# A change to a kernel

A Trainium2 kernel in raw Bass. Each change is traced through the code before it is run; then its result is given, and at the end why.

## The inputs

From the reference program:

~~~python
kernel_name = 'mk_adj_ffn_d1_adj_256_28a5c7'
~~~

The reference program's inputs, by name, type and shape:

~~~text
x: float32 [128, 128, 256]
adj: float32 [128, 128, 128]
L0_gnn_epsilon: float32 []
L0_gnn_W1: float32 [256, 1024]
L0_gnn_b1: float32 [1024]
L0_gnn_rms_weight: float32 [1024]
L0_gnn_W2: float32 [1024, 256]
L0_gnn_b2: float32 [256]
L0_ffn_router_w: float32 [8, 256]
L0_ffn_w1: float32 [8, 256, 256]
L0_ffn_b1: float32 [8, 256]
L0_ffn_w2: float32 [8, 256, 256]
L0_ffn_b2: float32 [8, 256]
~~~

## The kernel

This version passes the check below. Parts that the changes do not touch are left out, as marked.

~~~python
from contextlib import ExitStack
import concourse.bass as bass
from concourse import mybir
F32 = mybir.dt.float32
F32R = mybir.dt.float32r
U32 = mybir.dt.uint32
ALU = mybir.AluOpType
ACT = mybir.ActivationFunctionType
AX_X = mybir.AxisListType.X
P = 128
LN_EPS = 1e-5
RMS_EPS = 1e-6
def _events(NJ, NE, NT):
    ev = {}
    ev["bank"] = ([("logits", "moe")] + [(f"h{j}", "gnn") for j in range(NJ)]
                  + [("adjT", "next"), ("ss", "gnn"), ("rms", "gnn"),
                     ("combT", "moe"), ("b2_0", "moe"), ("b2_1", "moe"), ("agg0", "next"), ("agg1", "next"),
                     ("xT0", "gnn"), ("xT1", "gnn")])
    ev["hidden"] = [(f"{e}_{f}", "moe") for e in range(NE) for f in range(2)]
    ev["expert"] = [(f"{e}_{y}", "moe") for e in range(NE) for y in range(2)]
# ... lines 21 to 27 stand in the diff
    ev["hi"] = [("xn", "next"), ("adjT", "next"), ("agg0", "next"), ("agg1", "next"),
                ("xT0", "gnn"), ("xT1", "gnn")]
    ev["ln"] = ([(f"a_st{t}", "next") for t in range(NT)] + [(f"a_ag{t}", "next") for t in range(NT)]
# ... lines 31 to 41 stand in the diff
    ev["silu"] = [(f"{j}", "gnn") for j in range(NJ)]
    ev["act_lo"] = [(f"{j}", "gnn") for j in range(NJ)]
    ev["x2"] = [("0", "gnn"), ("1", "gnn")]
    ev["b2"] = [("0", "moe"), ("1", "moe")]
    ev["acc"] = [(f"{e}_{y}", "moe") for e in range(NE) for y in range(2)]
# ... lines 47 to 52 left out
def gnn_moe_kernel(nc, x, adj, eps, W1, b1, rms_w, W2, b2, router_w, w1, eb1, w2, eb2, out):
    NB, N, D = x.shape
    H = W1.shape[1]
    NE = router_w.shape[0]
    GB = 4
    T = GB * N
    NG = NB // GB
    NT = T // P
    KC = D // P
# ... lines 62 to 67 stand in the diff
        names = [n for n, _ in EV[sem]]
        where = names.index(what)
        part = EV[sem][where][1]
        if part not in parts(i):
# ... lines 72 to 77 left out
    class Step:
        def __init__(self, n, k=None):
            self.n, self.k = n, k
        def back(self, d):
            return Step(self.n - d, self.k)
        def at(self, f):
            if self.k is None:
                return f(self.n)
            slope = f(self.n + 2) - f(self.n)
            assert f(self.n + 4) - f(self.n + 2) == slope
            return f(self.n) + self.k * slope
        def has(self, part):
            return part in parts(self.n)
    with ExitStack() as ctx:
        def sb(name, shape, dt=F32):
            return ctx.enter_context(nc.sbuf_tensor(name, shape, dt))
        W1_hi, W1_lo = sb("W1_hi", [P, KC, H], F32R), sb("W1_lo", [P, KC, H], F32R)
# ... lines 95 to 113 stand in the diff
        acc = sb("acc", [P, 2, NT, D])
        xn = sb("xn", [P, NT, D])
        xn_hi, xn_lo = sb("xn_hi", [P, GB, D], F32R), sb("xn_lo", [P, GB, D], F32R)
        adjT_hi, adjT_lo = sb("adjT_hi", [P, GB, N], F32R), sb("adjT_lo", [P, GB, N], F32R)
        agg_hi, agg_lo = sb("agg_hi", [P, KC, T], F32R), sb("agg_lo", [P, KC, T], F32R)
        h = sb("h", [P, NJ, T])
        sq = sb("sq", [P, 2, T])
# ... lines 121 to 126 stand in the diff
        gelu_hi, gelu_lo = sb("gelu_hi", [P, 2, KC, T], F32R), sb("gelu_lo", [P, 2, KC, T], F32R)
        stats = sb("stats", [P, 2, NT, 6])
        mean_var = sb("mean_var", [P, 2, NT, 2])
        var_eps = sb("var_eps", [P, 2, NT])
# ... lines 131 to 136 stand in the diff
        expd = sb("expd", [P, NT, NE])
        rsum = sb("rsum", [P, 2, NT])
        prob = sb("prob", [P, NT, NE])
# ... lines 140 to 148 left out
        def bank(name):
            return ctx.enter_context(nc.psum_tensor(name, [P, 512], F32))
        A = [bank("A0"), bank("A1")]
        O = [bank("O0"), bank("O1")]
        HB = [bank("H0"), bank("H1")]
        Y = [bank("Y0"), bank("Y1")]
        BANK_OF = {"logits": 0, **{f"h{j}": (j + 1) % 2 for j in range(NJ)}, "ss": 1, "combT": 0,
                   "adjT": 0, "rms": 1, "b2_0": 0, "b2_1": 0, "agg0": 0, "agg1": 1, "xT0": 0, "xT1": 1}
        S = {name: ctx.enter_context(nc.semaphore(f"s_{name}")) for name in EV}
        s_x = [ctx.enter_context(nc.semaphore(f"s_x{p}")) for p in range(2)]
        s_adj = ctx.enter_context(nc.semaphore("s_adj_in"))
# ... lines 160 to 170 stand in the diff
            if it.k is None and v <= 0:
                return
            assert it.k is not None or v > 0
            assert count(sem, what, it.n) > 0, (sem, what, it.n)
            eng.wait_ge(S[sem], v)
        def wait_alone(eng, sem, what, it):
            wait(eng, sem, what, it)
# ... lines 178 to 201 stand in the diff
            def load_x(it, g, p):
                sp.dma_start(x_in[:, p, :, :], x[bass.ds(g * GB, GB), :, :].rearrange("b n d -> n b d")).then_inc(s_x[p], 16)
            def load_adj(it, g):
                sp.dma_start(adj_in[:, :, :], adj[bass.ds(g * GB, GB), :, :].rearrange("b n m -> n b m")).then_inc(s_adj, 16)
            def store(it, g, p):
# ... lines 207 to 227 stand in the diff
                wait(sp, "x2", "1", it)
                load_x(it, g, p)
                if it.has("moe"):
                    store(it, g - 3, 1 - p)
            body(Step(0), 2, 0)
# ... lines 233 to 241 left out
        def _(pool):
            pool.memset(ident[:, :], 0.0).then_inc(s_const, 1)
            pool.memset(ones[:, :], 1.0).then_inc(s_const, 1)
            pool.memset(neg_half[:, :], -0.5).then_inc(s_const, 1)
            pool.memset(e_base[:, :, :], 2.718281828459045).then_inc(s_const, 1)
            pool.iota(expert_no[:, :], [[1, NE]], base=0, channel_multiplier=0,
                      allow_small_or_imprecise_dtypes=True).then_inc(s_const, 1)
# ... lines 249 to 265 stand in the diff
                p = it.n % 2
                def gelu_low(e):
                    for f in range(2):
                        wait(pool, "gelu_hi", f"{e}_{f}", it)
# ... lines 270 to 315 left out
                if gnn:
                    wait(pool, "ln", f"b_x{NT - 1}", it)
                    pool.tensor_tensor(acc[:, p, :, :], acc[:, p, :, :], xn[:, :, :], ALU.add).then_inc(S["acc0"], 1)
# ... lines 319 to 330 stand in the diff
                def gelus(e):
                    for f in range(2):
                        wait(act, "hidden", f"{e}_{f}", it)
                        if e >= 1:
                            wait(act, "gelu_lo", f"{e - 1}_{f}", it)
                        elif prev.has("moe"):
                            wait(act, "gelu_lo", f"{NE - 1}_{f}", prev)
                        act.activation(gelu[:, f, :], HB[f][:, :], ACT.Gelu,
                                       bias=eb1_col[:, e, f:f + 1]).then_inc(S["gelu"], 1)
                def gelu_high(e):
                    for f in range(2):
# ... lines 342 to 344 left out
                        elif prev.has("moe"):
                            wait(act, "expert", f"{NE + e - 2}_1", prev)
                        act.activation(gelu_hi[:, e % 2, f, :], gelu[:, f, :], ACT.Copy).then_inc(S["gelu_hi"], 1)
                def hidden_rows(j):
                    wait(act, "bank", f"h{j}", it)
# ... lines 350 to 361 stand in the diff
                            wait(act, "sumsq", f"{j - 2}", it)
                        elif prev.has("gnn"):
                            wait(act, "sumsq", f"{NJ - 2 + j}", prev)
                        act.activation(sq[:, j % 2, :], h[:, j, :], ACT.Square).then_inc(S["sq"], 1)
                def tanhs(a, b):
                    for j in range(a, b):
# ... lines 368 to 372 left out
                        act.activation(tanh[:, j % 2, :], h[:, j, :], ACT.Tanh).then_inc(S["tanh"], 1)
                def silu_high(a, b):
                    for j in range(a, b):
                        wait(act, "silu", f"{j}", it)
                        if j >= 2:
                            wait(act, "w2", f"{j - 2}", it)
# ... lines 379 to 423 stand in the diff
                if gnn:
                    tanhs(0, 4)
                if moe:
                    gelus(4)
                if gnn:
                    silu_high(0, 2)
# ... lines 430 to 449 stand in the diff
                    for c in range(KC):
                        wait(act, "bank", f"agg{c}", it)
                        act.activation(agg_hi[:, c, :], A[BANK_OF[f"agg{c}"]][:, :], ACT.Copy).then_inc(S["hi"], 1)
                if moe:
                    gelu_high(7)
                if gnn:
# ... lines 456 to 476 stand in the diff
                moe, gnn, nxt = it.has("moe"), it.has("gnn"), it.has("next")
                p = it.n % 2
                q = 1 - p
                def norm_stats(which, part, src):
                    for t in range(NT):
                        dve.bn_stats(stats[:, part, t, :], src[:, t, :]).then_inc(S["ln"], 1)
# ... lines 483 to 486 left out
                    dve.tensor_scalar(var_eps[:, part, :], mean_var[:, part, :, 1], LN_EPS, None,
                                      ALU.add).then_inc(S["ln"], 1)
                def norm_apply(which, part, src):
                    wait(dve, "pow", which, it)
                    for t in range(NT):
                        dve.tensor_scalar(xn[:, t, :], src[:, t, :], mean_var[:, part, t, 0:1], rstd[:, part, t:t + 1],
# ... lines 493 to 500 stand in the diff
                        wait(dve, "pow", "exp", prev)
                    dve.tensor_tensor(shifted[:, :, :], logit[:, :, :], top_logit[:, :].unsqueeze(2).broadcast_to([P, NT, NE]),
                                      ALU.subtract).then_inc(S["router"], 1)
                def router_weights():
                    wait(dve, "pow", "exp", it)
                    dve.tensor_reduce(rsum[:, 0, :], expd[:, :, :], AX_X, ALU.add).then_inc(S["router"], 1)
# ... lines 507 to 518 left out
                    dve.tensor_copy(top_at_f[:, :, :], top_at[:, :, 0:2]).then_inc(S["router"], 1)
                    dve.tensor_tensor(pair[:, 0, :], top[:, :, 0], top[:, :, 1], ALU.add).then_inc(S["router"], 1)
                    wait(dve, "router", "pair", it)
                    dve.tensor_scalar(pair[:, 1, :], pair[:, 0, :], 1e-12, None, ALU.max).then_inc(S["router"], 1)
# ... lines 523 to 538 left out
                    dve.tensor_tensor(comb[:, :, :], wmask[:, 0, :, :], wmask[:, 1, :, :], ALU.add).then_inc(S["router"], 1)
                def expert_sum(e):
                    if e == 0:
                        wait(dve, "router", "comb", it)
                        wait(dve, "acc0", "xn2", prev)
                    else:
                        wait(dve, "acc", f"{e - 1}_1", it)
                    if e in (4, 5):
                        wait(dve, "b2", f"{e - 4}", it)
                    for y in range(2):
                        wait(dve, "expert", f"{e}_{y}", it)
                        for t in range(2):
                            tt = 2 * y + t
                            last = dve.scalar_tensor_tensor(out=acc[:, q, tt, :], in0=Y[y][:, t * D:(t + 1) * D],
                                                            scalar=comb[:, tt, e:e + 1], in1=acc[:, q, tt, :],
                                                            op0=ALU.mult, op1=ALU.add)
                        last.then_inc(S["acc"], 1)
# ... lines 556 to 562 stand in the diff
                    for j in range(a, b):
                        wait(dve, "tanh", f"{j}", it)
                        dve.scalar_tensor_tensor(out=h[:, j, :], in0=tanh[:, j % 2, :], scalar=1.0, in1=h[:, j, :],
                                                 op0=ALU.add, op1=ALU.mult).then_inc(S["silu"], 1)
                def silu_low(a, b):
                    for j in range(a, b):
                        wait(dve, "act_hi", f"{j}", it)
                        dve.tensor_tensor(act_lo[:, j % 2, :], h[:, j, :], act_hi[:, j % 2, :].bitcast(F32),
                                          ALU.subtract).then_inc(S["act_lo"], 1)
                def add_b2(y):
                    wait(dve, "bank", f"b2_{y}", it)
                    wait(dve, "acc", f"{3 + y}_1", it)
                    a = acc[:, q, 2 * y:2 * y + 2, :].rearrange("p t d -> p (t d)")
                    dve.tensor_tensor(a, A[BANK_OF[f"b2_{y}"]][:, :], a, ALU.add).then_inc(S["b2"], 1)
# ... lines 577 to 594 stand in the diff
                    wait(dve, "bank", "adjT", it)
# ... lines 596 to 644 stand in the diff
                if gnn:
                    wait(dve, "w2", f"{NJ - 1}", it)
                    wait(dve, "xb", "x", prev)
# ... lines 648 to 658 left out
                if gnn:
                    norm_apply("b", 1, acc[:, p])
                if moe:
                    expert_sum(6)
                if gnn:
                    for c in range(KC):
# ... lines 665 to 676 stand in the diff
                return pe.matmul(dst, lo, m_hi, start=False, stop=stop, skip_group_check=True)
            def body(it):
                prev = it.back(1)
                moe, gnn, nxt = it.has("moe"), it.has("gnn"), it.has("next")
                def expert_hidden(e):
                    for f in range(2):
# ... lines 683 to 688 left out
                        for c in range(KC):
                            fs = slice(f * P, (f + 1) * P)
                            mm = three(HB[f][:, :], w1_hi[:, e, c, fs], w1_lo[:, e, c, fs], xT_hi[:, c, :], xT_lo[:, c, :],
                                       c == 0, c == KC - 1)
                        mm.then_inc(S["hidden"], 1)
                def expert_out(e):
                    for f in range(2):
                        wait(pe, "gelu_lo", f"{e}_{f}", it)
                    for y in range(2):
                        if e >= 1:
                            wait(pe, "acc", f"{e - 1}_{y}", it)
                        elif prev.has("moe"):
                            wait(pe, "acc", f"{NE - 1}_{y}", prev)
                        for t in range(2):
                            ts = slice((2 * y + t) * P, (2 * y + t + 1) * P)
                            for f in range(2):
                                mm = three(Y[y][:, t * D:(t + 1) * D], gelu_hi[:, e % 2, f, ts], gelu_lo[:, e % 2, f, ts],
                                           w2_hi[:, e, f, :], w2_lo[:, e, f, :], f == 0, f == 1)
                        mm.then_inc(S["expert"], 1)
                def hidden_rows(j):
                    if j == 0:
                        wait(pe, "lo", "xT1", prev)
                        wait(pe, "lo", "agg1", prev)
                        if it.n == 0:
                            pe.wait_ge(s_wlo, 1)
                    elif j == 1:
                        if moe:
                            wait(pe, "router", "copy", it)
# ... lines 717 to 723 stand in the diff
                                   c == 0, c == KC - 1)
                    mm.then_inc(S["bank"], 1)
                def logits():
# ... lines 727 to 740 stand in the diff
                    mm.then_inc(S["bank"], 1)
                def comb_transposed():
                    wait(pe, "router", "comb", it)
# ... lines 744 to 750 stand in the diff
                        mm = pe.matmul(A[0][0:NE, t * P:(t + 1) * P], comb[:, t, :], ident[:, :], start=True, stop=True)
                    mm.then_inc(S["bank"], 1)
# ... lines 753 to 759 stand in the diff
                def rms_rows():
                    wait(pe, "rms", "diag", it)
                    pe.matmul(A[1][:, :], ones[:, :], sumsq[:, :], start=True,
                              stop=True).then_inc(S["bank"], 1)
                def b2_rows(y):
# ... lines 765 to 768 left out
                    for t in range(2):
                        tt = 2 * y + t
                        mm = pe.matmul(A[0][:, t * D:(t + 1) * D], combT[:, tt * P:(tt + 1) * P], eb2_sb[:, :], start=True, stop=True)
                    mm.then_inc(S["bank"], 1)
                def project(j):
                    wait(pe, "act_lo", f"{j}", it)
                    if j == 0:
# ... lines 776 to 782 stand in the diff
                            mm = three(O[y][:, t * D:(t + 1) * D], act_hi[:, j % 2, ts], act_lo[:, j % 2, ts],
                                       W2_hi[:, j, :], W2_lo[:, j, :], j == 0 and t == 0, j == NJ - 1)
                    mm.then_inc(S["w2"], 1)
                def aggregate():
                    wait(pe, "lo", "xn", it)
                    wait(pe, "lo", "adjT", it)
                    for c in range(KC):
# ... lines 790 to 795 left out
                        for b in range(GB):
                            mm = three(A[c][:, b * P:(b + 1) * P], xn_hi[:, b, cs], xn_lo[:, b, cs], adjT_hi[:, b, :], adjT_lo[:, b, :],
                                       True, True)
                        mm.then_inc(S["bank"], 1)
                def tokens_transposed():
                    for c in range(KC):
# ... lines 802 to 810 left out
                        for t in range(NT):
                            mm = pe.transpose(A[c][:, t * P:(t + 1) * P], xn[:, t, c * P:(c + 1) * P], ident[:, :])
                        mm.then_inc(S["bank"], 1)
# ... lines 814 to 820 stand in the diff
                        hidden_rows(j)
                if moe:
                    expert_hidden(1)
                if gnn:
                    for j in range(NJ // 2, NJ):
                        hidden_rows(j)
                if moe:
                    expert_out(0)
# ... lines 829 to 838 stand in the diff
                if moe:
                    expert_out(2)
# ... lines 841 to 877 left out
def kernel(**inputs):
# ... lines 879 to 884 left out
    for name in _INS:
# ... lines 886 to 889 left out
        args.append(nc.dram_tensor(f"in_{name}_dram", a.shape, _mybir.dt.from_np(a.dtype), kind="ExternalInput").ap())
    for i, (shape, dtype) in enumerate(_OUTS):
        dt = _mybir.dt.from_np(_np.dtype(dtype))
        args.append(nc.dram_tensor(f"out_{i}_dram", shape, dt, kind="ExternalOutput").ap())
# ... lines 894 to 897 left out
~~~

## The check

Each version is built for the chip and then run in the instruction-level simulator with its race detector on. The run must end, and the outputs must be finite and agree with the reference within bounds. A version can fail by a data race, a semaphore race, a deadlock, NaN or inf, wrong values, a read of memory that it has not written, or a refusal by the build. The simulator fills memory that was never written with NaN and refuses most reads of bytes that still belong to an earlier tile.

## Change 1, to the kernel above

~~~diff
--- before.py
+++ after.py
@@ -21,7 +21,7 @@
     ev["w2"] = [(f"{j}", "gnn") for j in range(NJ)]
     ev["gelu"] = [(f"{e}_{f}", "moe") for e in range(NE) for f in range(2)]
     ev["gelu_hi"] = [(f"{e}_{f}", "moe") for e in range(NE) for f in range(2)]
-    ev["h"] = [(f"{j}", "gnn") for j in range(NJ)]
+    ev["h_even"] = [(f"{j}", "gnn") for j in range(0, NJ, 2)]
     ev["sq"] = [(f"{j}", "gnn") for j in range(NJ)]
     ev["tanh"] = [(f"{j}", "gnn") for j in range(NJ)]
     ev["act_hi"] = [(f"{j}", "gnn") for j in range(NJ)]
@@ -31,11 +31,12 @@
                 + [("a_var", "next")] + [(f"a_x{t}", "next") for t in range(NT)]
                 + [(f"b_st{t}", "gnn") for t in range(NT)] + [(f"b_ag{t}", "gnn") for t in range(NT)]
                 + [("b_var", "gnn")] + [(f"b_x{t}", "gnn") for t in range(NT)])
-    ev["router"] = ([(n, "moe") for n in ["copy", "max", "shift", "sum", "rsum", "prob"]]
+    ev["router"] = ([(n, "moe") for n in ["copy", "parts", "max", "shift", "sum", "rsum", "prob"]]
                     + [(f"top{t}", "moe") for t in range(NT)] + [(f"idx{t}", "moe") for t in range(NT)]
                     + [(n, "moe") for n in ["cast", "pair", "floor", "rpair", "w", "m0", "m1", "c0", "c1", "comb", "combT"]])
     ev["lo"] = [("xn", "next"), ("adjT", "next"), ("agg0", "next"), ("agg1", "next"),
                 ("xT0", "gnn"), ("xT1", "gnn")]
+    ev["h_odd"] = [(f"{j}", "gnn") for j in range(1, NJ, 2)]
     ev["adj"] = [("epsI", "next")]
     ev["rms"] = [("ms", "gnn"), ("diag", "gnn")]
     ev["y"] = [(f"{j}", "gnn") for j in range(NJ)]
@@ -62,6 +63,7 @@
     NJ = H // P
     assert (N, D, T, KC) == (P, 256, 512, 2)
     EV = _events(NJ, NE, NT)
+    H_SEM = ["h_even", "h_odd"]
     def parts(i):
         return [n for n, on in (("next", -1 <= i < NG - 1), ("gnn", 0 <= i < NG), ("moe", 1 <= i <= NG)) if on]
     def count(sem, what, i):
@@ -95,19 +97,21 @@
         W2_hi, W2_lo = sb("W2_hi", [P, NJ, D], F32R), sb("W2_lo", [P, NJ, D], F32R)
         w1_hi, w1_lo = sb("w1_hi", [P, NE, KC, D], F32R), sb("w1_lo", [P, NE, KC, D], F32R)
         w2_hi, w2_lo = sb("w2_hi", [P, NE, KC, D], F32R), sb("w2_lo", [P, NE, KC, D], F32R)
-        wr = sb("wr", [P, KC, NE])
-        wr_hi, wr_lo = sb("wr_hi", [P, KC, NE], F32R), sb("wr_lo", [P, KC, NE], F32R)
+        wr_split = sb("wr_split", [P, KC, 2, NE], F32R)
         ident = sb("ident", [P, P])
         ones = sb("ones", [P, P])
         neg_half = sb("neg_half", [P, NT])
         e_base = sb("e_base", [P, NT, NE])
         expert_no = sb("expert_no", [P, NE])
         eps_col = sb("eps_col", [P, 1])
-        b1_col = sb("b1_col", [P, NJ])
-        rms_w_col = sb("rms_w_col", [P, NJ])
+        ROWS = 2 * NJ + 2 * KC * NE
+        cols = sb("cols", [P, ROWS])
+        b1_col = cols[:, 0:NJ]
+        rms_w_col = cols[:, NJ:2 * NJ]
+        eb1_col = cols[:, 2 * NJ:2 * NJ + KC * NE].rearrange("p (e k) -> p e k", k=KC)
+        wr = cols[:, 2 * NJ + KC * NE:ROWS].rearrange("p (k e) -> p k e", k=KC)
         half_w = sb("half_w", [P, NJ])
         b2_row = sb("b2_row", [P, D])
-        eb1_col = sb("eb1_col", [P, NE, KC])
         eb2_sb = sb("eb2_sb", [NE, D])
         x_in = sb("x_in", [P, 2, GB, D])
         adj_in = sb("adj_in", [P, GB, N])
@@ -121,6 +125,7 @@
         sumsq = sb("sumsq", [P, T])
         diag = sumsq[:, :].rearrange("p (t n) -> p t n", t=NT)
         tanh = sb("tanh", [P, 2, T])
+        rows = tanh[0:ROWS, 0, 0:P]
         act_hi, act_lo = sb("act_hi", [P, 2, T], F32R), sb("act_lo", [P, 2, T], F32R)
         xT_hi, xT_lo = sb("xT_hi", [P, KC, T], F32R), sb("xT_lo", [P, KC, T], F32R)
         gelu = sb("gelu", [P, 2, T])
@@ -131,6 +136,7 @@
         rstd = sb("rstd", [P, 2, NT])
         ms_eps = sb("ms_eps", [P, NT])
         rrms = sb("rrms", [P, NT])
+        logit2 = sb("logit2", [P, NT, 2, NE])
         logit = sb("logit", [P, NT, NE])
         top_logit = sb("top_logit", [P, NT])
         shifted = sb("shifted", [P, NT, NE])
@@ -160,11 +166,13 @@
         s_out = [ctx.enter_context(nc.semaphore(f"s_out{p}")) for p in range(2)]
         s_small = ctx.enter_context(nc.semaphore("s_small"))
         s_const = ctx.enter_context(nc.semaphore("s_const"))
-        s_stage = [ctx.enter_context(nc.semaphore(f"s_stage{p}")) for p in range(4)]
+        s_stage = [ctx.enter_context(nc.semaphore(f"s_stage{p}")) for p in range(2 + NE)]
         s_whi = ctx.enter_context(nc.semaphore("s_whi"))
         s_wlo = ctx.enter_context(nc.semaphore("s_wlo"))
         s_passed = ctx.enter_context(nc.semaphore("s_passed"))
         s_wr = ctx.enter_context(nc.semaphore("s_wr"))
+        s_turned = ctx.enter_context(nc.semaphore("s_turned"))
+        s_cols = ctx.enter_context(nc.semaphore("s_cols"))
         s_halfw = ctx.enter_context(nc.semaphore("s_halfw"))
         def wait(eng, sem, what, it):
             v = it.at(lambda i: count(sem, what, i))
@@ -178,24 +186,39 @@
             eng.sem_inc(s_passed, 1)
         def loaded(eng, sem, it, g, per=2):
             eng.wait_ge(sem, it.at(lambda i: 16 * (g(i) // per + 1)))
-        SMALL = 7
+        SMALL = 16 * 8
         CONST = 6
-        def iterations(eng, body):
-            for i in range(-1, 2):
+        def iterations(eng, body, first=-1):
+            for i in range(first, 2):
                 body(Step(i))
             with eng.Fori(0, (NG - 4) // 2) as k:
                 body(Step(2, k))
                 body(Step(3, k))
             for i in range(NG - 2, NG + 1):
                 body(Step(i))
-        W1_stage = acc[:, :, :, :].rearrange("p a t d -> p (a t d)")
-        w1_stage = h[:, :, :].rearrange("p j t -> p (j t)")
+        gelu_stage = gelu[:, :, :].rearrange("p f t -> p (f t)")
+        acc_stage = acc[:, 1, :, :].rearrange("p t d -> p (t d)")
         STAGES = [
-            (W1_stage, W1.rearrange("(k p) h -> p k h", p=P), W1_hi, W1_lo, "p k h -> p (k h)"),
-            (w1_stage, w1.rearrange("e (k p) f -> p (e k) f", p=P), w1_hi, w1_lo, "p e k f -> p (e k f)"),
-            (W1_stage, W2.rearrange("(j p) d -> p j d", p=P), W2_hi, W2_lo, "p j d -> p (j d)"),
-            (w1_stage, w2.rearrange("e (k p) f -> p (e k) f", p=P), w2_hi, w2_lo, "p e k f -> p (e k f)"),
+            (h[:, 0:NJ // 2, :].rearrange("p j t -> p (j t)"), W1.rearrange("(k p) h -> p k h", p=P),
+             W1_hi[:, :, :].rearrange("p k h -> p (k h)"), W1_lo[:, :, :].rearrange("p k h -> p (k h)")),
+            (h[:, NJ // 2:NJ, :].rearrange("p j t -> p (j t)"), W2.rearrange("(j p) d -> p j d", p=P),
+             W2_hi[:, :, :].rearrange("p j d -> p (j d)"), W2_lo[:, :, :].rearrange("p j d -> p (j d)")),
         ]
+        for w, hi, lo in ((w1, w1_hi, w1_lo), (w2, w2_hi, w2_lo)):
+            for e in range(0, NE, 2):
+                STAGES.append(([gelu_stage, acc_stage][(e // 2) % 2],
+                               w[e:e + 2].rearrange("e (k p) f -> p (e k) f", p=P),
+                               hi[:, e:e + 2, :, :].rearrange("p e k f -> p (e k f)"),
+                               lo[:, e:e + 2, :, :].rearrange("p e k f -> p (e k f)")))
+        STAGES_AT = {2: (4, 5), 4: (6, 7), 6: (8, 9)}
+        def split_high(act, n):
+            src, _, hi, _ = STAGES[n]
+            act.wait_ge(s_stage[n], 16)
+            act.activation(hi, src, ACT.Copy).then_inc(s_whi, 1)
+        def split_low(dve, n):
+            src, _, hi, lo = STAGES[n]
+            dve.wait_ge(s_whi, n + 1)
+            dve.tensor_tensor(lo, src, hi.bitcast(F32), ALU.subtract).then_inc(s_wlo, 1)
         block = ctx.enter_context(nc.Block())
         @block.sync
         def _(sp):
@@ -207,21 +230,21 @@
                 wait(sp, "acc", f"{NE - 1}_1", it)
                 sp.dma_start(out[bass.ds(g * GB, GB), :, :].rearrange("b n d -> n b d"), acc[:, p, :, :]).then_inc(s_out[p], 16)
             def stage(n):
-                dst, src, _, _, _ = STAGES[n]
+                dst, src, _, _ = STAGES[n]
+                if n >= 4:
+                    sp.wait_ge(s_wlo, n - 1)
                 sp.dma_start(dst.rearrange("p (a b) -> p a b", b=src.shape[2]), src).then_inc(s_stage[n], 16)
-            stage(0)
             load_x(None, 0, 0)
             load_adj(None, 0)
+            stage(0)
             load_x(None, 1, 1)
             stage(1)
-            sp.wait_ge(s_whi, 1)
-            sp.wait_ge(s_wlo, 1)
             stage(2)
-            sp.wait_ge(s_whi, 2)
-            sp.wait_ge(s_wlo, 2)
             stage(3)
             wait(sp, "lo", "adjT", Step(-1))
             load_adj(None, 1)
+            for n in range(4, len(STAGES)):
+                stage(n)
             def body(it, g, p):
                 wait(sp, "lo", "adjT", it)
                 load_adj(it, g)
@@ -249,17 +272,8 @@
             pool.wait_ge(s_const, 1)
             pool.affine_select(out=ident[:, :], in_=ident[:, :], compare_op=ALU.not_equal, fill=1.0, base=0,
                                pattern=[[-1, P]], channel_multiplier=1).then_inc(s_const, 1)
-            with nc.allow_non_contiguous_dma(reason="a few small vectors by column"):
-                pool.dma_start(b1_col[:, :], b1.rearrange("(j p) -> p j", p=P)).then_inc(s_small, 16)
-                pool.dma_start(rms_w_col[:, :], rms_w.rearrange("(j p) -> p j", p=P)).then_inc(s_small, 16)
-                pool.dma_start(eb1_col[:, :, :], eb1.rearrange("e (k p) -> p e k", p=P)).then_inc(s_small, 16)
-                for kc in range(KC):
-                    pool.dma_start(wr[:, kc, :], router_w[:, kc * P:(kc + 1) * P].rearrange("e p -> p e")).then_inc(s_small, 16)
-                pool.dma_start(eb2_sb[:, :], eb2).then_inc(s_small, 16)
-                pool.dma_start(eps_col[:, :], eps.partition_broadcast(P)).then_inc(s_small, 16)
-                pool.dma_start(b2_row[:, :], b2.partition_broadcast(P)).then_inc(s_small, 16)
             pool.wait_ge(s_const, CONST)
-            pool.wait_ge(s_small, 16 * (SMALL + 1))
+            pool.wait_ge(s_small, SMALL)
             def body(it):
                 prev = it.back(1)
                 moe, gnn, nxt = it.has("moe"), it.has("gnn"), it.has("next")
@@ -319,12 +333,18 @@
             iterations(pool, body)
         @block.scalar
         def _(act):
-            for n in range(4):
-                src, _, hi, _, flat = STAGES[n]
-                act.wait_ge(s_stage[n], 16)
-                hi_flat = hi[tuple([slice(None)] * len(hi.shape))].rearrange(flat)
-                act.activation(hi_flat, src, ACT.Copy).then_inc(s_whi, 1)
-            act.wait_ge(s_small, 16 * (SMALL + 1))
+            act.dma_start(rows[0:NJ], b1.rearrange("(j p) -> j p", p=P)).then_inc(s_small, 16)
+            act.dma_start(rows[NJ:2 * NJ], rms_w.rearrange("(j p) -> j p", p=P)).then_inc(s_small, 16)
+            r0 = 2 * NJ
+            act.dma_start(rows[r0:r0 + KC * NE], eb1.rearrange("e (k p) -> (e k) p", p=P)).then_inc(s_small, 16)
+            for kc in range(KC):
+                r0 = 2 * NJ + KC * NE + kc * NE
+                act.dma_start(rows[r0:r0 + NE], router_w[:, kc * P:(kc + 1) * P]).then_inc(s_small, 16)
+            act.dma_start(eb2_sb[:, :], eb2).then_inc(s_small, 16)
+            act.dma_start(eps_col[:, :], eps.partition_broadcast(P)).then_inc(s_small, 16)
+            act.dma_start(b2_row[:, :], b2.partition_broadcast(P)).then_inc(s_small, 16)
+            act.wait_ge(s_small, SMALL)
+            act.wait_ge(s_cols, 1)
             def body(it):
                 prev = it.back(1)
                 moe, gnn, nxt = it.has("moe"), it.has("gnn"), it.has("next")
@@ -350,12 +370,12 @@
                     if prev.has("gnn"):
                         wait(act, "act_lo", f"{j}", prev)
                     elif it.n == 0:
-                        act.wait_ge(s_wlo, 4)
+                        act.wait_ge(s_wlo, 2)
                     act.activation(h[:, j, :], A[BANK_OF[f"h{j}"]][:, :], ACT.Identity,
-                                   bias=b1_col[:, j:j + 1]).then_inc(S["h"], 1)
+                                   bias=b1_col[:, j:j + 1]).then_inc(S["h_even"], 1)
                 def squares(a, b):
                     for j in range(a, b):
-                        wait(act, "h", f"{j}", it)
+                        wait(act, H_SEM[j % 2], f"{j}", it)
                         if j == 2:
                             wait(act, "sumsq", "1", it)
                         elif j > 2:
@@ -379,45 +399,43 @@
                         elif prev.has("gnn"):
                             wait(act, "w2", f"{NJ + j - 2}", prev)
                         act.activation(act_hi[:, j % 2, :], h[:, j, :], ACT.Copy).then_inc(S["act_hi"], 1)
+                def stages(slot):
+                    if it.n == 0:
+                        for n in STAGES_AT[slot]:
+                            split_high(act, n)
                 if moe:
                     gelus(0)
                 if gnn:
                     hidden_rows(0)
-                    hidden_rows(1)
                 if moe:
                     gelu_high(0)
                 if gnn:
                     hidden_rows(2)
-                    hidden_rows(3)
-                    squares(0, 2)
+                    squares(0, 3)
                 if moe:
                     gelus(1)
                 if gnn:
                     hidden_rows(4)
-                    squares(2, 3)
-                    hidden_rows(5)
-                    squares(3, 4)
+                    squares(3, 5)
                 if moe:
                     gelu_high(1)
                 if gnn:
                     hidden_rows(6)
-                    squares(4, 5)
-                    hidden_rows(7)
-                    squares(5, 6)
-                if moe:
-                    gelus(2)
-                if gnn:
-                    squares(6, 8)
+                    squares(5, 7)
                 if nxt:
                     wait(act, "ln", f"a_x{NT - 1}", it)
                     if prev.has("next"):
                         wait(act, "bank", "agg1", prev)
                     act.activation(xn_hi[:, :, :], xn[:, :, :], ACT.Copy).then_inc(S["hi"], 1)
-                if moe:
+                if gnn:
+                    squares(7, 8)
+                if moe:
+                    gelus(2)
                     gelu_high(2)
                 if nxt:
                     wait(act, "adj", "epsI", it)
                     act.activation(adjT_hi[:, :, :], adj_in[:, :, :], ACT.Copy).then_inc(S["hi"], 1)
+                stages(2)
                 if moe:
                     gelus(3)
                     gelu_high(3)
@@ -430,20 +448,25 @@
                     tanhs(4, 6)
                 if moe:
                     gelu_high(4)
+                if gnn:
+                    silu_high(2, 4)
+                stages(4)
                 if moe:
                     gelus(5)
                 if gnn:
-                    silu_high(2, 4)
                     tanhs(6, 8)
                     silu_high(4, 5)
                 if moe:
                     gelu_high(5)
+                if gnn:
+                    silu_high(5, 7)
                 if moe:
                     gelus(6)
                 if gnn:
-                    silu_high(5, 8)
+                    silu_high(7, 8)
                 if moe:
                     gelu_high(6)
+                stages(6)
                 if moe:
                     gelus(7)
                 if nxt:
@@ -456,21 +479,22 @@
                     for c in range(KC):
                         wait(act, "bank", f"xT{c}", it)
                         act.activation(xT_hi[:, c, :], A[BANK_OF[f"xT{c}"]][:, :], ACT.Copy).then_inc(S["hi"], 1)
-            iterations(act, body)
+            split_high(act, 0)
+            body(Step(-1))
+            for n in range(1, 4):
+                split_high(act, n)
+            iterations(act, body, 0)
         @block.vector
         def _(dve):
-            for n in range(4):
-                src, _, hi, lo, flat = STAGES[n]
-                dve.wait_ge(s_whi, n + 1)
-                ix = tuple([slice(None)] * len(hi.shape))
-                dve.tensor_tensor(lo[ix].rearrange(flat), src, hi[ix].rearrange(flat).bitcast(F32),
-                                  ALU.subtract).then_inc(s_wlo, 1)
             dve.wait_ge(s_const, CONST)
-            dve.wait_ge(s_small, 16 * (SMALL + 1))
-            dve.tensor_copy(wr_hi[:, :, :], wr[:, :, :]).then_inc(s_wr, 1)
+            dve.wait_ge(s_small, SMALL)
+            dve.wait_ge(s_turned, 1)
+            dve.tensor_copy(cols[:, :], A[1][:, 0:ROWS]).then_inc(s_cols, 1)
+            dve.wait_ge(s_cols, 1)
+            dve.tensor_copy(wr_split[:, :, 0, :], wr).then_inc(s_wr, 1)
             dve.wait_ge(s_wr, 1)
-            dve.tensor_tensor(wr_lo[:, :, :], wr[:, :, :], wr_hi[:, :, :].bitcast(F32), ALU.subtract).then_inc(s_wr, 1)
-            dve.tensor_scalar(half_w[:, :], rms_w_col[:, :], 0.5, None, ALU.mult).then_inc(s_halfw, 1)
+            dve.tensor_tensor(wr_split[:, :, 1, :], wr, wr_split[:, :, 0, :].bitcast(F32), ALU.subtract).then_inc(s_wr, 1)
+            dve.tensor_scalar(half_w[:, :], rms_w_col, 0.5, None, ALU.mult).then_inc(s_halfw, 1)
             dve.wait_ge(s_halfw, 1)
             def body(it):
                 prev = it.back(1)
@@ -493,8 +517,10 @@
                                           ALU.subtract, ALU.mult).then_inc(S["ln"], 1)
                 def router_shift():
                     wait(dve, "bank", "logits", it)
-                    dve.tensor_copy(logit[:, :, :], A[0][:, 0:NT * NE].rearrange("p (t e) -> p t e", t=NT)).then_inc(S["router"], 1)
+                    dve.tensor_copy(logit2[:, :, :, :], A[0][:, 0:2 * NT * NE].rearrange("p (t s e) -> p t s e", t=NT, s=2)).then_inc(S["router"], 1)
                     wait(dve, "router", "copy", it)
+                    dve.tensor_tensor(logit[:, :, :], logit2[:, :, 0, :], logit2[:, :, 1, :], ALU.add).then_inc(S["router"], 1)
+                    wait(dve, "router", "parts", it)
                     dve.tensor_reduce(top_logit[:, :], logit[:, :, :], AX_X, ALU.max).then_inc(S["router"], 1)
                     wait(dve, "router", "max", it)
                     if prev.has("moe"):
@@ -556,7 +582,7 @@
                 def y_row(j):
                     if j == 0:
                         wait(dve, "bank", "rms", it)
-                    wait(dve, "h", f"{j}", it)
+                    wait(dve, H_SEM[j % 2], f"{j}", it)
                     dve.scalar_tensor_tensor(out=h[:, j, :], in0=h[:, j, :], scalar=half_w[:, j:j + 1], in1=A[1][:, :],
                                              op0=ALU.mult, op1=ALU.mult).then_inc(S["y"], 1)
                 def silu_rows(a, b):
@@ -577,18 +603,37 @@
                 def low_of_bank(name, lo, hi):
                     wait(dve, "hi", name, it)
                     dve.tensor_tensor(lo, A[BANK_OF[name]][:, :], hi.bitcast(F32), ALU.subtract).then_inc(S["lo"], 1)
+                def hidden_rows(j):
+                    wait(dve, "bank", f"h{j}", it)
+                    if prev.has("gnn"):
+                        wait(dve, "act_lo", f"{j}", prev)
+                    elif it.n == 0:
+                        dve.wait_ge(s_wlo, 2)
+                    dve.tensor_scalar(h[:, j, :], A[BANK_OF[f"h{j}"]][:, :], b1_col[:, j:j + 1], None,
+                                      ALU.add).then_inc(S["h_odd"], 1)
+                def stages(slot):
+                    if it.n == 0:
+                        for n in STAGES_AT[slot]:
+                            split_low(dve, n)
                 if moe:
                     router_shift()
                 if nxt:
                     loaded(dve, s_x[q], it, lambda i: i + 1)
                     norm_stats("a", 0, x_in[:, q])
+                if gnn:
+                    hidden_rows(1)
+                if nxt:
+                    if prev.has("gnn"):
+                        wait(dve, "acc0", "xn2", prev)
+                    norm_apply("a", 0, x_in[:, q])
+                if gnn:
+                    hidden_rows(3)
                 if moe:
                     router_weights()
-                if nxt:
-                    if it.n >= 0:
-                        if prev.has("gnn"):
-                            wait(dve, "acc0", "xn2", prev)
-                    norm_apply("a", 0, x_in[:, q])
+                if gnn:
+                    hidden_rows(5)
+                    hidden_rows(7)
+                if nxt:
                     wait(dve, "hi", "xn", it)
                     dve.tensor_tensor(xn_lo[:, :, :], xn[:, :, :], xn_hi[:, :, :].bitcast(F32), ALU.subtract).then_inc(S["lo"], 1)
                 if nxt:
@@ -596,49 +641,53 @@
                     dve.scalar_tensor_tensor(out=adj_in[:, :, :], in0=ident[:, :].unsqueeze(1).broadcast_to([P, GB, N]),
                                              scalar=eps_col[:, 0:1], in1=A[0][:, :].rearrange("p (b n) -> p b n", b=GB),
                                              op0=ALU.mult, op1=ALU.add).then_inc(S["adj"], 1)
+                if moe:
+                    expert_sum(0)
+                if nxt:
+                    wait(dve, "hi", "adjT", it)
+                    dve.tensor_tensor(adjT_lo[:, :, :], adj_in[:, :, :], adjT_hi[:, :, :].bitcast(F32), ALU.subtract).then_inc(S["lo"], 1)
                 if gnn:
                     wait(dve, "bank", "ss", it)
                     dve.tensor_scalar(ms_eps[:, :], A[1][:, 0:NT], 1.0 / H, RMS_EPS, ALU.mult, ALU.add).then_inc(S["rms"], 1)
-                if moe:
-                    expert_sum(0)
-                if nxt:
-                    wait(dve, "hi", "adjT", it)
-                    dve.tensor_tensor(adjT_lo[:, :, :], adj_in[:, :, :], adjT_hi[:, :, :].bitcast(F32), ALU.subtract).then_inc(S["lo"], 1)
                 if gnn:
                     wait(dve, "pow", "rms", it)
                     dve.tensor_tensor(diag, ident[:, :].unsqueeze(1).broadcast_to([P, NT, P]),
                                       rrms[:, :].unsqueeze(2).broadcast_to([P, NT, P]), ALU.mult).then_inc(S["rms"], 1)
+                stages(2)
                 if moe:
                     expert_sum(1)
                 if gnn:
                     for j in range(4):
                         y_row(j)
                     silu_rows(0, 2)
+                    y_row(4)
+                    y_row(5)
                 if moe:
                     expert_sum(2)
                 if gnn:
-                    y_row(4)
-                    silu_rows(2, 3)
-                    y_row(5)
-                    silu_rows(3, 4)
+                    silu_rows(2, 4)
                     silu_low(0, 2)
+                    y_row(6)
+                    y_row(7)
+                    silu_rows(4, 5)
+                    silu_low(2, 4)
                 if moe:
                     wait(dve, "bank", "combT", it)
                     dve.tensor_copy(combT[:, :], A[0][0:NE, :]).then_inc(S["router"], 1)
+                stages(4)
+                if moe:
                     expert_sum(3)
                 if gnn:
-                    y_row(6)
-                    silu_rows(4, 5)
-                    y_row(7)
-                    silu_low(2, 4)
                     silu_rows(5, 7)
                     silu_low(4, 5)
                     silu_rows(7, 8)
+                    silu_low(5, 7)
                 if moe:
                     add_b2(0)
                     expert_sum(4)
                 if gnn:
-                    silu_low(5, 8)
+                    silu_low(7, 8)
+                stages(6)
                 if moe:
                     add_b2(1)
                     expert_sum(5)
@@ -665,12 +714,16 @@
                         low_of_bank(f"xT{c}", xT_lo[:, c, :], xT_hi[:, c, :])
                 if moe:
                     expert_sum(7)
-            iterations(dve, body)
+            split_low(dve, 0)
+            body(Step(-1))
+            for n in range(1, 4):
+                split_low(dve, n)
+            iterations(dve, body, 0)
         @block.tensor
         def _(pe):
             pe.wait_ge(s_const, CONST)
-            pe.wait_ge(s_small, 16 * (SMALL + 1))
-            pe.wait_ge(s_wr, 2)
+            pe.wait_ge(s_small, SMALL)
+            pe.transpose(A[1][:, 0:ROWS], rows, ident[0:ROWS, 0:ROWS]).then_inc(s_turned, 1)
             def three(dst, hi, lo, m_hi, m_lo, start, stop):
                 pe.matmul(dst, hi, m_hi, start=start, stop=False, skip_group_check=True)
                 pe.matmul(dst, hi, m_lo, start=False, stop=False, skip_group_check=True)
@@ -717,7 +770,7 @@
                         else:
                             wait(pe, "lo", "agg0", prev)
                     else:
-                        wait(pe, "h", f"{j - 2}", it)
+                        wait(pe, H_SEM[j % 2], f"{j - 2}", it)
                     js = slice(j * P, (j + 1) * P)
                     for c in range(KC):
                         mm = three(A[BANK_OF[f"h{j}"]][:, :], W1_hi[:, c, js], W1_lo[:, c, js], agg_hi[:, c, :], agg_lo[:, c, :],
@@ -727,14 +780,20 @@
                     wait(pe, "lo", "xT1", prev)
                     if nxt or prev.has("next"):
                         wait(pe, "lo", "agg1", prev)
+                    if it.n == 1:
+                        pe.wait_ge(s_wr, 2)
                     for t in range(NT):
+                        both = A[0][:, 2 * t * NE:2 * (t + 1) * NE]
+                        ts = slice(t * P, (t + 1) * P)
                         for c in range(KC):
-                            ts = slice(t * P, (t + 1) * P)
-                            mm = three(A[0][:, t * NE:(t + 1) * NE], xT_hi[:, c, ts], xT_lo[:, c, ts], wr_hi[:, c, :], wr_lo[:, c, :],
-                                       c == 0, c == KC - 1)
+                            w_both = wr_split[:, c, :, :].rearrange("p s e -> p (s e)")
+                            pe.matmul(both, xT_hi[:, c, ts], w_both, start=c == 0, stop=False, skip_group_check=True)
+                        for c in range(KC):
+                            mm = pe.matmul(both[:, 0:NE], xT_lo[:, c, ts], wr_split[:, c, 0, :], start=False, stop=c == KC - 1,
+                                           skip_group_check=True)
                     mm.then_inc(S["bank"], 1)
                 def sum_squares():
-                    wait(pe, "h", f"{NJ - 2}", it)
+                    wait(pe, "h_even", f"{NJ - 2}", it)
                     wait(pe, "sumsq", f"{NJ - 1}", it)
                     for t in range(NT):
                         mm = pe.matmul(A[1][:, t:t + 1], sumsq[:, t * P:(t + 1) * P], ones[:, 0:1], start=True, stop=True)
@@ -744,7 +803,7 @@
                     if nxt:
                         wait(pe, "adj", "epsI", it)
                     elif gnn:
-                        wait(pe, "h", f"{NJ - 1}", it)
+                        wait(pe, "h_odd", f"{NJ - 1}", it)
                     else:
                         wait(pe, "router", "copy", it)
                     for t in range(NT):
@@ -753,7 +812,7 @@
                 def adj_transposed():
                     loaded(pe, s_adj, it, lambda i: i + 1, per=1)
                     if gnn:
-                        wait(pe, "h", f"{NJ - 1}", it)
+                        wait(pe, "h_odd", f"{NJ - 1}", it)
                     for b in range(GB):
                         mm = pe.transpose(A[0][:, b * P:(b + 1) * P], adj_in[:, b, :], ident[:, :])
                     mm.then_inc(S["bank"], 1)
@@ -776,7 +835,7 @@
                         if prev.has("gnn"):
                             wait(pe, "x2", "1", prev)
                         if it.n == 0:
-                            pe.wait_ge(s_wlo, 3)
+                            pe.wait_ge(s_wlo, 2)
                     for y in range(2):
                         for t in range(2):
                             ts = slice((2 * y + t) * P, (2 * y + t + 1) * P)
@@ -814,7 +873,7 @@
                 if moe:
                     logits()
                     if it.n == 1:
-                        pe.wait_ge(s_wlo, 4)
+                        pe.wait_ge(s_wlo, len(STAGES))
                     expert_hidden(0)
                 if gnn:
                     for j in range(NJ // 2):
@@ -829,10 +888,11 @@
                     expert_hidden(2)
                 if nxt:
                     adj_transposed()
+                if moe:
+                    expert_out(1)
                 if gnn:
                     sum_squares()
                 if moe:
-                    expert_out(1)
                     expert_hidden(3)
                 if gnn:
                     rms_rows()
~~~

### Trace

1. The hunks, in order.
 - Events: `h` becomes `h_even` and `h_odd`, and `router` gains `parts`.
 - Buffers: `wr_split`, `cols` and `logit2` are added, and `rows` is a view of `tanh`.
 - Semaphores: ten `s_stage`, plus `s_turned` and `s_cols`.
 - `STAGES` now has ten entries staged in `h`, `gelu` and `acc[:, 1]`, and SP issues them later.
 - Small loads move from Pool to ACT and load rows. PE transposes them into A[1].
 - ACT and DVE share the hidden rows, and the splits are spread into iteration 0.
 - Logits use 16 columns per token tile.
 - ACT, DVE and PE orders change.

2. Small loads. ACT issues b1, rms_w, eb1, two router pieces, eb2, eps and b2, which is eight DMAs. `SMALL = 16 * 8` is 128, the full sum, so no partial count can satisfy it. Before, `16 * (SMALL + 1)` with SMALL 7 was the same 128. With H=1024 and NE=8 (eight hidden rows and experts), ROWS is 16+32=48. Rows 0-7 hold b1, 8-15 rms_w, 16-31 eb1, and 32-39 and 40-47 the router, so every byte of `rows` is written. The transpose takes [48,128] with a 48x48 identity to [128,48]. `cols` then reads eb1 as (e k) and the router as (k e), matching the row orders.

3. Does anything reuse A[1] or `tanh` too early? PE increments `s_turned`; DVE copies A[1], increments `s_cols` and waits for it. The next A[1] write is agg1 in body(-1), behind `lo` increments that DVE makes later. ACT waits `s_cols` before any tanh. Both are closed.

4. Stage sizes. W1 takes 2*1024=2048 elements in h[:, 0:4], and W2 takes 8*256=2048 in h[:, 4:8]. Each expert pair takes 4*256=1024; `gelu` holds 2*512 and `acc[:, 1]` holds 4*256. Stages 2 to 9 alternate the two. For n>=4 SP waits `s_wlo >= n - 1`, so stage 4 waits for 3, which is `split_low(2)`, the last reader of that buffer. Stage 9 waits for 8, which is `split_low(7)`. Each low split also waits for its high split, so ACT has finished reading.

5. Do the stages meet live data? `h` is first written at iteration 0 after `s_wlo >= 2` on both engines. `gelu` is first written at iteration 1, after `hidden`, which PE produces after `s_wlo >= len(STAGES)`, that is 10. `acc[:, 1]` has p=1 first at iteration 1; its DVE writer waits for `w2` 7, which PE produces after `s_wlo >= len(STAGES)`, so `split_low(9)` is complete. W1, W2 and router users wait for 1, 2 and `s_wr` 2. These waits cover each weight.

6. Can start-up stall? ACT performs `split_high(0)`, body(-1), then 1 to 3; DVE mirrors this. Adjacency group 1 is loaded before stage 4. In iteration 0, slot 2 splits 4 and 5, whose loads need `s_wlo` 3 and 4, both reached earlier. Slot 4 needs loads 6 and 7, released by 5 and 6. Slot 6 needs 8 and 9, released by 7 and 8. SP reaches body(0) after 8; group 2 is first needed at iteration 1. No cycle appears among these.

7. Hidden rows. Row j uses bank (j+1)%2, so even rows are in A[1] and odd rows in A[0]. ACT drains one and DVE the other. PE row j waits `H_SEM[j % 2]` at j-2, the previous reader of the same bank. `adj_transposed` on A[0] waits `h_odd` 7; `sum_squares` on A[1] waits `h_even` 6. Each semaphore has one incrementing engine, in order. DVE may read PSUM with a [P,1] scalar. The write of h[:, j] waits `act_lo` j of the previous iteration. A bank conflict is therefore closed.

8. Logits. For each t, columns 16t to 16t+15 receive xT_hi times both parts, c=0 starting and c=1 adding; then xT_lo times the high part adds to the first eight. The Trainium skill says a start clears the bits of the whole bank, not the data. Tile t+1 starts only after tile t is complete, so earlier sums survive. DVE copies 64 columns, increments `copy`, waits for it, adds the halves, increments `parts`, and waits before the max. This order matches `ev["router"]`, and row 1's reuse of A[0] waits `copy`, the bank read. All three products remain.

9. ACT and DVE order in the steady state. ACT `squares(0, 3)` needs DVE row 1, issued after the norm statistics. Row 3 follows `norm_apply`, whose `pow` comes from Pool. `expert_sum(0)` now precedes the wait on `ss`, and PE now issues `expert_out(1)` before `sum_squares`, so the two moves agree. `expert_out(1)` needs acc 0, which DVE supplies before `ss`.

10. Could the new placements form a cycle? `squares(3, 5)` precedes `gelu_high(1)` and needs sumsq 2 from Pool. DVE `silu_low(2, 4)` now precedes the combT copy and `expert_sum(3)`; it needs `act_hi` 2 and 3, thus `w2` 0 and 1. That stalls if PE places `expert_out(4)` or `b2_rows` before `project(1)`, or Pool places `gelu_low(1)` before sumsq 2. Those PE and Pool lines are left out, so this stays open; the printed part shows no cycle.

11. In-place updates. `y_row` overwrites h after `rms`, which follows `sumsq`, hence the squares. `tanh`, `silu` and `act_lo` events keep ascending order on one engine. The guard `it.n >= 0` dropped from `norm_apply` is covered by `prev.has("gnn")`: at -1 and 0 it is false, and at 1 true.

12. Build matters. The new DMAs have contiguous last dimensions, and eps has one element per partition. The F32R output of the router split is as before. Growth in SBUF is small, and the second weight stage reuses old buffers.

13. No certain fault is found. The riskiest new access is the reuse of `gelu` and `acc[:, 1]` as staging, closed by `sp.wait_ge(s_wlo, n - 1)` and PE's `len(STAGES)` wait. The remaining risk is a deadlock from an order in unprinted PE or Pool lines. The forecast is a pass.

Verdict before the run: it passes the check (chance of passing: 77 in 100).

### Result

The version passed the check.

## Why change 1 passed

A near version deadlocked:

~~~text
DeadlockException: Deadlock detected!
simulate(): machine quiescent with 43 timeline(s) still parked — deadlock:
  core 0 I-1044: parked on SemWait { wait: SyncWait { sync_type: semaphore, id: 101, ant_name: Some("s_hidden"), wait_mode: sem_ge_imm, wait_value: Some(7), wait_reg: None }, receive_overhead_ns: 4 }
  core 0 I-2495: parked on SemWait { wait: SyncWait { sync_type: semaphore, id: 100, ant_name: Some("s_bank"), wait_mode: sem_ge_imm, wait_value: Some(29), wait_reg: None }, receive_overhead_ns: 7 }
[cut]
~~~

From that version to this one:

~~~diff
--- before.py
+++ after.py
@@ -642,12 +642,12 @@
                                              scalar=eps_col[:, 0:1], in1=A[0][:, :].rearrange("p (b n) -> p b n", b=GB),
                                              op0=ALU.mult, op1=ALU.add).then_inc(S["adj"], 1)
+                if moe:
+                    expert_sum(0)
+                if nxt:
+                    wait(dve, "hi", "adjT", it)
+                    dve.tensor_tensor(adjT_lo[:, :, :], adj_in[:, :, :], adjT_hi[:, :, :].bitcast(F32), ALU.subtract).then_inc(S["lo"], 1)
                 if gnn:
                     wait(dve, "bank", "ss", it)
                     dve.tensor_scalar(ms_eps[:, :], A[1][:, 0:NT], 1.0 / H, RMS_EPS, ALU.mult, ALU.add).then_inc(S["rms"], 1)
-                if moe:
-                    expert_sum(0)
-                if nxt:
-                    wait(dve, "hi", "adjT", it)
-                    dve.tensor_tensor(adjT_lo[:, :, :], adj_in[:, :, :], adjT_hi[:, :, :].bitcast(F32), ALU.subtract).then_inc(S["lo"], 1)
                 if gnn:
                     wait(dve, "pow", "rms", it)
~~~

The risky place is the pair of reorderings on PE and DVE. PE now issues `expert_out(1)` before `sum_squares()`, and `expert_out(1)` executes `wait(pe, "acc", f"{e - 1}_{y}", it)`, so it needs the increments of `expert_sum(0)`. DVE issues `expert_sum(0)` before `wait(dve, "bank", "ss", it)`, so both queues agree.

The near version kept the `ss` wait first. DVE then waited for PE's `sum_squares`, PE waited in `expert_out(1)` for `acc` 0, and `expert_sum(0)` stood behind the `ss` wait.

The message fits. `s_bank` gains 3 in iteration -1 and 15 in iteration 0. In iteration 1, `logits` is 19, the hidden rows 20 to 27, `adjT` 28 and `ss` 29: I-2495 is likely DVE at that wait. `s_hidden` 7 is `3_0`, so I-1044 is likely ACT in `gelus(3)`, held because PE's `expert_hidden(3)` follows `sum_squares`. PE's own parked wait is not among the lines shown.

The kernel before the change had `sum_squares()` ahead of `expert_out(1)`, which protected the older DVE order. The rule, from code and message: a wait must not stand ahead, on its queue, of the work its producer needs.

The trace in hindsight. The forecast was right. Step 9 decided it: it paired the moved `expert_sum(0)` with the moved `expert_out(1)` and saw that `acc` 0 is supplied before `ss`. The near run confirms that this order matters. Step 10 left a possible deadlock open because the Pool and PE lines that order `gelu_low(1)`, `sumsq`, `project(1)` and `b2_rows` are left out; the pass settles that doubt for the simulator. Steps 9 and 10 also name Pool as the source of `pow` and `sumsq`, which rests on left-out lines. A run on a chip is not run.

To carry over. When a change moves one engine's work ahead of another step, check that each engine feeding it issues the needed producer before waiting on the step that was pushed back. Here `expert_out(1)` before `sum_squares()` required `expert_sum(0)` before the `ss` wait.
